# Frame-to-frame video attention with split-precision matmuls, batch normalisation and residual add

A Trainium2 kernel in raw Bass, and a series of changes to it. Each change is traced through the code, then its result is given.

Each video has eight frames and seven attention steps, and a step is cut into eight strips of 128 query rows, giving 56 slots that the engines walk in a software pipeline. The tensor engine computes scores, the `z` and value projections and the attended output; the frames, `z`, the values and the turned probabilities are each split into a high part by ScalarE and a low part by VectorE or GpSimd. VectorE and ScalarE do the softmax, VectorE transposes 32x32 blocks into `Q`, and `carry` moves those blocks between partitions by DMA into `turned` or into the low half of `ps`. Frames live in a three-slot ring `xs` whose low half `landing` receives the DMA, and semaphore counts, most of them built by `nth`, order the hand-overs in the slots. A last phase aggregates the statistics, then scales each attended frame and adds `x`.

## The inputs

The reference program's inputs, by name, type and shape:

~~~text
x: float32 [32, 256, 32, 32]
L0_conv_w1: float32 [256, 256]
L0_conv_b1: float32 [256]
L0_conv_w2: float32 [256, 256]
L0_conv_b2: float32 [256]
L0_conv_w0: float32 [256, 256]
L0_conv_b0: float32 [256]
L0_conv_gamma: float32 [256]
L0_conv_beta: float32 [256]
~~~

## The kernel

This version passes the check below.

~~~python
from contextlib import ExitStack
import numpy as np
import concourse.bass as bass
from concourse import mybir
from concourse.alu_op_type import AluOpType as ALU
ACT = mybir.ActivationFunctionType
F32 = mybir.dt.float32
F32R = mybir.dt.float32r
AX_X = mybir.AxisListType.X
P = 128
T = 8
SBUF_START = 16640
EPS = 1e-5
STEPS = T - 1
STRIPS = 8
SLOTS = STEPS * STRIPS
BLOCK = 32
CARRY = 4
LAG = 8
HEAD = 12
XRING = 3
STAGES = 2
N_STRIP = SLOTS
N_PAIR = SLOTS // 4
N_Z = 2 * STEPS
N_VAL = 4 * T
N_SPLIT = 2 * T
N_OUT = 4 * T
CARRIED = 16 * 16
def nth(v, per_video, index):
    return v * per_video + (index + 1)
def values_frame(k, last=False):
    step, strip = divmod(k, STRIPS)
    if k == SLOTS - 1:
        return None if last else T
    return step + 1 if strip == (STRIPS - 1 if step < 2 else 4) else None
def nth_by_two(v, per_video, index):
    assert per_video % 2 == 0 and index % 2 == 1
    return (v * (per_video // 2) + (index + 1) // 2) * 2
def units_of_slot(k):
    units = [("scores", k)]
    step, strip = divmod(k, STRIPS)
    if strip == STRIPS - 1:
        units += [("z", 2 * (step + 1) + m) for m in range(2)]
    frame = values_frame(k)
    if frame is not None:
        units += [("values", 4 * frame + j) for j in range(4)]
    return units
BUFFERS = 3
UNITS = [u for k in range(SLOTS) for u in units_of_slot(k)]
assert len(UNITS) % BUFFERS == 0
BUFFER = {u: n % BUFFERS for n, u in enumerate(UNITS)}
def before_in_buffer(unit):
    n = UNITS.index(unit) - BUFFERS
    kind, index = UNITS[n]
    return (kind, index) if n >= 0 else (kind, index - {"scores": N_STRIP, "z": N_Z, "values": N_VAL}[kind])
def out_quarter(k):
    step, eighth = divmod(k - LAG, STRIPS)
    return step, eighth // 4, eighth % 4 // 2, eighth % 2 == 1
def out_tiles(k):
    step, half, m, _ = out_quarter(k)
    if step == 0:
        return [(f, 4 * half + 2 * m + f) for f in range(2)]
    if step > 0:
        return [(step + 1, 4 * (step + 1) + 2 * half + m)]
    frame = step + 1 + STEPS
    return [(frame, 4 * frame + 2 * half + m - N_OUT)]
def conv_attention_norm(nc, x, w1, b1, w2, b2, w0, b0, gamma, beta, out):
    N, C, H, W = x.shape
    HW = H * W
    VIDEOS = N // T
    assert C == 2 * P and HW == STRIPS * P and N % T == 0
    SCALE = float(C) ** -0.5
    CW = C + 2
    HALF = HW // 2
    x_d = x.rearrange("n (c p) h w -> n p c (h w)", p=P)
    out_d = out.rearrange("n (c p) h w -> n p c (h w)", p=P)
    attended_d = nc.dram_tensor("attended", (N, P, 2, HW), F32, kind="Internal").ap()
    with ExitStack() as ctx:
        def sem(name):
            return ctx.enter_context(nc.semaphore(name))
        places = {}
        top = [SBUF_START]
        def sb(name, shape, dt, at=None):
            size = int(np.prod(shape[1:])) * 4
            places[name] = top[0] if at is None else at
            if at is None:
                top[0] += -(-size // 32) * 32
            return nc.alloc_sbuf_tensor_at(name, shape, dt, offset=places[name])
        def psum(name, shape):
            return ctx.enter_context(nc.psum_tensor(name, shape, F32))
        stats = sb("stats", [P, 2, 2 * N, 6], F32)
        gamma_c = sb("gamma_c", [P, 2], F32)
        beta_c = sb("beta_c", [P, 2], F32)
        weights_loaded = sem("weights_loaded")
        ident_zero = sem("ident_zero")
        ident_ready = sem("ident_ready")
        prep_mm = sem("prep_mm")
        prep_hi = sem("prep_hi")
        prep_ready = sem("prep_ready")
        x_loaded = sem("x_loaded")
        x_hi = sem("x_hi")
        x_split = sem("x_split")
        scores_done = sem("scores_done")
        max_done = sem("max_done")
        shift_done = sem("shift_done")
        exp_done = sem("exp_done")
        recip_done = sem("recip_done")
        probs_done = sem("probs_done")
        flipped = sem("flipped")
        carried = [sem(f"carried{i}") for i in range(2)]
        turned_hi = sem("turned_hi")
        turned_split = sem("turned_split")
        z_done = sem("z_done")
        z_hi = sem("z_hi")
        z_split = sem("z_split")
        values_done = sem("values_done")
        values_hi = sem("values_hi")
        values_split = sem("values_split")
        out_done = sem("out_done")
        out_copied = sem("out_copied")
        stats_done = sem("stats_done")
        out_stored = [sem(f"out_stored{i}") for i in range(STAGES)]
        xs = sb("xs", [P, XRING, 2, 2, HW], F32R)
        zs = sb("zs", [P, 2, 2, HW], F32R)
        vs = sb("vs", [P, 2, 2, STRIPS, C], F32R)
        ps = sb("ps", [P, 2, 2, HALF // BLOCK, STRIPS, BLOCK], F32R)
        Q = sb("Q", [P, 2, P // BLOCK, 2, STRIPS, BLOCK], F32)
        turned = sb("turned", [P, 2 * P // BLOCK, STRIPS, BLOCK], F32)
        probs = sb("probs", [P, HW], F32)
        stage = sb("stage", [P, STAGES, HALF], F32)
        mh = sb("mh", [P, 2, C], F32R)
        ml = sb("ml", [P, 2, C], F32R)
        wvh = sb("wvh", [P, 2, CW], F32R)
        wvl = sb("wvl", [P, 2, CW], F32R)
        r_bias = sb("r_bias", [P, 1], F32)
        b0_c = sb("b0_c", [P, 2], F32)
        u_c = sb("u_c", [P, 2], F32)
        b1_c = sb("b1_c", [P, 2], F32)
        b2_c = sb("b2_c", [P, 2], F32)
        ident = sb("ident", [P, P], F32)
        r_all = sb("r_all", [P, T, STRIPS], F32)
        negmax = sb("negmax", [P, 2], F32)
        shift = sb("shift", [P, 2], F32)
        total = sb("total", [P, 2], F32)
        inverse = sb("inverse", [P, 2], F32)
        xh, xl = xs[:, :, 0], xs[:, :, 1]
        zh, zl = zs[:, 0], zs[:, 1]
        vh, vl = vs[:, :, 0], vs[:, :, 1]
        ph, pl = ps[:, :, 0], ps[:, :, 1]
        sp = [psum(f"sp{i}", [P, 2, HALF]) for i in range(BUFFERS)]
        op = [psum(f"op{i}", [P, HALF]) for i in range(2)]
        FRAME = 2 * HW * 4
        homes = [("xs", 0), ("xs", 2), ("vs", 0), ("xs", 4), ("zs", 0), ("Q", 0), ("ps", 0), ("ps", 2)]
        RING = len(homes)
        ROUNDS = N // RING
        assert N % RING == 0
        pairs = [sb(f"pair{i}", [P, 2, 2, HW], F32, at=places[name] + k * FRAME) for i, (name, k) in enumerate(homes)]
        moments = sb("moments", [P, 2, 2], F32)
        varied = sb("varied", [P, 2], F32)
        root = sb("root", [P, 2], F32)
        guess = sb("guess", [P, 2], F32)
        error = sb("error", [P, 2], F32)
        gain = sb("gain", [P, 2], F32)
        offset = sb("offset", [P, 2], F32)
        chain = sem("chain")
        var_ready = sem("var_ready")
        root_ready = sem("root_ready")
        affine_ready = sem("affine_ready")
        pair_loaded = [sem(f"pair_loaded{i}") for i in range(RING)]
        pair_scaled = sem("pair_scaled")
        pair_summed = sem("pair_summed")
        pair_stored = [sem(f"pair_stored{i}") for i in range(RING)]
        w1_s, w2_s, w0_s = [sb(name, [P, 2, C], F32, at=places["Q"] + n * 2 * C * 4)
                            for n, name in enumerate(("w1_s", "w2_s", "w0_s"))]
        def strip_of(parts, k):
            blocks = parts.shape[1]
            first = k % 2 + (8 * (k // 2 % 2) if blocks == HALF // BLOCK else 0)
            return parts[:, first:first - k % 2 + 8:2].rearrange("p i j s -> p i (j s)")
        def arrival(k):
            return turned[:] if k // 2 % 2 == 0 else strips_landing[:, (k // 4) % 2]
        landing = sb("landing", [P, XRING, 2, 2, HW], F32, at=places["xs"])[:, :, 1]
        strips_landing = sb("strips_landing", list(ps.shape), F32, at=places["ps"])[:, :, 1]
        def span(a, b):
            return slice(a * P, b * P)
        with nc.Block() as block:
            @block.gpsimd
            def _(pool):
                nc.gpsimd.memset(ident[:], 0.0).then_inc(ident_zero, 1)
                pool.wait_ge(ident_zero, 1)
                nc.gpsimd.affine_select(out=ident[:], in_=ident[:], compare_op=ALU.not_equal, fill=1.0,
                                        base=0, pattern=[[-1, P]], channel_multiplier=1).then_inc(ident_ready, 1)
                def turned_lo_of(v, k):
                    half = (k // 4) % 2
                    pool.wait_ge(turned_hi, nth(v, N_STRIP, k))
                    nc.gpsimd.tensor_tensor(strip_of(pl[:, half], k), strip_of(arrival(k), k),
                                            strip_of(ph[:, half].bitcast(F32), k), ALU.subtract
                                            ).then_inc(turned_split, 1)
                for k in range(CARRY, HEAD):
                    turned_lo_of(0, k - CARRY)
                with pool.Fori(0, VIDEOS - 1) as v:
                    for k in range(HEAD, SLOTS):
                        turned_lo_of(v, k - CARRY)
                    for k in range(HEAD):
                        turned_lo_of(v + 1, k - CARRY)
                for k in range(HEAD, SLOTS + CARRY):
                    turned_lo_of(VIDEOS - 1, k - CARRY)
            @block.sync
            def _(sp_):
                for dst, src in ((w1_s, w1), (w2_s, w2), (w0_s, w0)):
                    sp_.dma_start(dst[:], src.rearrange("(t p) c -> p t c", p=P)).then_inc(weights_loaded, 16)
                with nc.allow_non_contiguous_dma(reason="five columns of 256 numbers"):
                    for dst, src in ((b1_c, b1), (b2_c, b2), (b0_c, b0), (gamma_c, gamma), (beta_c, beta)):
                        sp_.dma_start(dst[:], src.rearrange("(t p) -> p t", p=P)).then_inc(weights_loaded, 16)
                def load_x(v, frame):
                    sp_.dma_start(landing[:, frame % T % XRING], x_d[v * T + frame]).then_inc(x_loaded, 16)
                def carry(v, k):
                    sp_.wait_ge(flipped, nth(v, N_STRIP, k))
                    if k // 2 % 2 == 0 and not (isinstance(v, int) and nth(v, N_STRIP, k - 4) <= 0):
                        sp_.wait_ge(turned_split, nth_by_two(v, N_STRIP, k - 4))
                    to = arrival(k)
                    base = to.shape[1] - 2 * P // BLOCK if k // 2 % 2 else 0
                    for i in range(P // BLOCK):
                        for j in range(P // BLOCK):
                            sp_.dma_start(
                                to[BLOCK * j:BLOCK * (j + 1), base + 2 * i:base + 2 * i + 2],
                                Q[BLOCK * i:BLOCK * (i + 1), k // 2 % 2, j]).then_inc(carried[k // 2 % 2], 16)
                def load_pair(n, i):
                    sp_.dma_start(pairs[i][:, 0], attended_d[n]).then_inc(pair_loaded[i], 16)
                    sp_.dma_start(pairs[i][:, 1], x_d[n]).then_inc(pair_loaded[i], 16)
                def slot(v, k, first=False, last=False, tail=False):
                    step, strip = divmod(k, STRIPS)
                    if not tail:
                        if strip == 0:
                            sp_.wait_ge(z_done, nth(v, N_Z, 2 * step + 1))
                            load_x(v, step + 1)
                        if k % 4 == 1:
                            carry(v, k)
                    _, half, m, second = out_quarter(k)
                    if second and not (first and k < LAG):
                        for frame, tile in out_tiles(k):
                            n = v * T + (frame if tile >= 0 else frame - T)
                            sp_.wait_ge(out_copied, nth(v, N_OUT, tile))
                            sp_.dma_start(attended_d[n][:, m, half * HALF:(half + 1) * HALF],
                                          stage[:, tile % STAGES, :]).then_inc(out_stored[tile % STAGES], 16)
                    if k % 4 == 3 and not tail:
                        carry(v, k)
                    if k == SLOTS - 5 and not last and not tail:
                        sp_.wait_ge(x_hi, nth(v, N_SPLIT, 2 * 7))
                        load_x(v, T)
                for k in range(HEAD):
                    slot(0, k, first=True)
                with sp_.Fori(0, VIDEOS - 1) as v:
                    for k in range(HEAD, SLOTS):
                        slot(v, k)
                    for k in range(HEAD):
                        slot(v + 1, k)
                end = VIDEOS - 1
                left = {
                    STRIPS * 6: [(0, [(z_done, nth(end, N_Z, 2 * 6 + 1))])],
                    SLOTS - 3: [(1, [(values_done, nth(end, N_VAL, 4 * 7 + 3))])],
                    SLOTS: [(2, [(out_done, nth(end, N_OUT, 4 * 6 + 3))]),
                            (3, [(scores_done, VIDEOS * N_STRIP)]), (4, [])],
                    SLOTS + 3: [(5, [(c, VIDEOS * N_PAIR * CARRIED) for c in carried])],
                    SLOTS + 4: [(6, [(out_done, nth(end, N_OUT, 4 * 7 + 1))]), (7, [])],
                }
                for k in range(HEAD, SLOTS + LAG):
                    if k < SLOTS:
                        slot(end, k, last=True)
                    else:
                        slot(VIDEOS, k - SLOTS, tail=True)
                    if k == STRIPS * 6:
                        for s in out_stored:
                            sp_.wait_ge(s, 16 * end * N_OUT // STAGES)
                    for i, waits in left.get(k, []):
                        for done, count in waits:
                            sp_.wait_ge(done, count)
                        load_pair(i, i)
                for s in out_stored:
                    sp_.wait_ge(s, 16 * VIDEOS * N_OUT // STAGES)
                with sp_.Fori(1, ROUNDS) as g:
                    for i in range(RING):
                        sp_.wait_ge(pair_stored[i], 16 * g)
                        load_pair(g * RING + i, i)
            @block.tensor
            def _(pe):
                def product(outs, weights, movings, start=True, stop=True):
                    n = len(weights)
                    for c, (w_hi, w_lo) in enumerate(weights):
                        for w, part in ((w_hi, 0), (w_hi, 1), (w_lo, 0)):
                            for h, o in enumerate(outs):
                                mm = nc.tensor.matmul(o, w, movings[c][h][part],
                                                      start=start and c == 0 and part == 0 and w is w_hi,
                                                      stop=stop and c == n - 1 and w is w_lo)
                    return mm
                pe.wait_ge(weights_loaded, 16 * 8)
                pe.wait_ge(ident_ready, 1)
                for i in range(2):
                    for o in range(2):
                        nc.tensor.matmul(sp[0][:, i, 0:C], w1_s[:, o, span(i, i + 1)], w2_s[:, o, :],
                                         start=o == 0, stop=o == 1)
                for i in range(2):
                    for o in range(2):
                        nc.tensor.transpose(sp[1][:, i, span(o, o + 1)], w0_s[:, o, span(i, i + 1)], ident[:])
                for at, (w, b) in enumerate(((w2_s, b1_c), (w1_s, b2_c))):
                    for m in range(2):
                        for o in range(2):
                            nc.tensor.matmul(op[0][:, 2 * at + m:2 * at + m + 1], w[:, o, span(m, m + 1)],
                                             b[:, o:o + 1], start=o == 0, stop=o == 1)
                for o in range(2):
                    mm = nc.tensor.matmul(op[0][:, 4:5], b1_c[:, o:o + 1].to_broadcast([P, P]),
                                          b2_c[:, o:o + 1], start=o == 0, stop=o == 1)
                mm.then_inc(prep_mm, 1)
                def wait_buffer(v, unit):
                    kind, index = before_in_buffer(unit)
                    if kind == "scores":
                        if not (isinstance(v, int) and nth(v, N_STRIP, index) <= 0):
                            pe.wait_ge(exp_done, nth(v, N_STRIP, index))
                    elif kind == "z":
                        pe.wait_ge(z_split, nth(v, N_Z, index))
                    else:
                        pe.wait_ge(values_split, nth(v, N_VAL, index))
                def scores(v, k):
                    step, strip = divmod(k, STRIPS)
                    key = max(step - 1, 0) % XRING
                    wait_buffer(v, ("scores", k))
                    if strip == 0:
                        pe.wait_ge(z_split, nth(v, N_Z, 2 * step + 1))
                    a = span(strip, strip + 1)
                    halves = [slice(h * HALF, (h + 1) * HALF) for h in range(2)]
                    product([sp[BUFFER["scores", k]][:, h, :] for h in range(2)],
                            [(zh[:, c, a], zl[:, c, a]) for c in range(2)],
                            [[(xh[:, key, c, s], xl[:, key, c, s]) for s in halves] for c in range(2)]
                            ).then_inc(scores_done, 1)
                def make_z(v, frame):
                    for m in range(2):
                        index = 2 * frame + m
                        q = frame % STEPS % XRING
                        wait_buffer(v, ("z", index))
                        pe.wait_ge(x_split, nth(v, N_SPLIT, 2 * (frame if frame < STEPS else T) + 1))
                        halves = [slice(h * HALF, (h + 1) * HALF) for h in range(2)]
                        product([sp[BUFFER["z", index]][:, h, :] for h in range(2)],
                                [(mh[:, c, span(m, m + 1)], ml[:, c, span(m, m + 1)]) for c in range(2)],
                                [[(xh[:, q, c, s], xl[:, q, c, s]) for s in halves] for c in range(2)]
                                ).then_inc(z_done, 1)
                def make_values(v, frame):
                    q = frame % T % XRING
                    for j in range(4):
                        index = 4 * frame + j
                        wait_buffer(v, ("values", index))
                        pe.wait_ge(x_split, nth(v, N_SPLIT, 2 * frame + 1))
                        for i in range(2):
                            a = span(2 * j + i, 2 * j + i + 1)
                            mm = product([sp[BUFFER["values", index]][:, i, 0:CW]],
                                         [(xh[:, q, c, a], xl[:, q, c, a]) for c in range(2)],
                                         [[(wvh[:, c, :], wvl[:, c, :])] for c in range(2)])
                        mm.then_inc(values_done, 1)
                def attend(v, k):
                    step, half, m, second = out_quarter(k)
                    for frame, tile in out_tiles(k):
                        if not second:
                            if m == 0:
                                pe.wait_ge(turned_split, nth(v, N_STRIP, STRIPS * step + 4 * half + 3))
                                pe.wait_ge(values_split, nth(v, N_VAL, 4 * (step + 1) + 3 if step >= 0 else -1))
                            if not (isinstance(v, int) and nth(v, N_OUT, tile - 2) <= 0):
                                pe.wait_ge(out_copied, nth(v, N_OUT, tile - 2))
                        gs = range(4 * second, 4 * second + 4)
                        mm = product([op[tile % 2][:].rearrange("p (n s) -> p n s", s=BLOCK)],
                                     [(vh[:, frame % 2, g, span(m, m + 1)], vl[:, frame % 2, g, span(m, m + 1)])
                                      for g in gs],
                                     [[(ph[:, half, :, g, :], pl[:, half, :, g, :])] for g in gs],
                                     start=not second, stop=second)
                        if second:
                            mm.then_inc(out_done, 1)
                def slot(v, k, first=False, last=False):
                    step, strip = divmod(k, STRIPS)
                    scores(v, k)
                    if strip == STRIPS - 1 and not (last and step == STEPS - 1):
                        make_z(v, step + 1)
                    if not (first and k < LAG):
                        attend(v, k)
                    frame = values_frame(k, last)
                    if frame is not None:
                        make_values(v, frame)
                pe.wait_ge(prep_ready, 1)
                make_z(-1, STEPS)
                make_values(-1, T)
                for k in range(HEAD):
                    slot(0, k, first=True)
                with pe.Fori(0, VIDEOS - 1) as v:
                    for k in range(HEAD, SLOTS):
                        slot(v, k)
                    for k in range(HEAD):
                        slot(v + 1, k)
                for k in range(HEAD, SLOTS):
                    slot(VIDEOS - 1, k, last=True)
                for k in range(LAG):
                    attend(VIDEOS, k)
            @block.scalar
            def _(act):
                act.dma_start(landing[:, 0], x_d[0]).then_inc(x_loaded, 16)
                act.wait_ge(prep_mm, 1)
                nc.scalar.activation(mh[:], sp[0][:, :, 0:C], ACT.Copy, scale=SCALE).then_inc(prep_hi, 1)
                nc.scalar.activation(wvh[:, :, 0:C], sp[1][:, :, 0:C], ACT.Copy).then_inc(prep_hi, 1)
                def split_x(v, frame, c):
                    q = frame % T % XRING
                    act.wait_ge(x_loaded, 16 * nth(v, T, frame))
                    nc.scalar.activation(xh[:, q, c, :], landing[:, q, c, :], ACT.Copy).then_inc(x_hi, 1)
                def values_hi_of(v, frame):
                    for j in range(4):
                        act.wait_ge(values_done, nth(v, N_VAL, 4 * frame + j))
                        nc.scalar.activation(vh[:, frame % 2, 2 * j:2 * j + 2, :],
                                             sp[BUFFER["values", 4 * frame + j]][:, :, 0:C],
                                             ACT.Copy).then_inc(values_hi, 1)
                def z_hi_of(v, index):
                    for m in range(2):
                        act.wait_ge(z_done, nth(v, N_Z, index + m))
                        nc.scalar.activation(zh[:, m, :], sp[BUFFER["z", index + m]][:].rearrange("p a b -> p (a b)"),
                                             ACT.Identity, bias=u_c[:, m:m + 1]).then_inc(z_hi, 1)
                def turned_hi_of(v, k):
                    act.wait_ge(carried[k // 2 % 2], CARRIED * nth(v, N_PAIR, k // 4))
                    if k % 4 == 0 and not (isinstance(v, int) and v == 0 and k + CARRY - 1 < LAG):
                        act.wait_ge(out_done, nth(v, N_OUT, out_tiles(k + CARRY - 1)[-1][1]))
                    nc.scalar.activation(strip_of(ph[:, (k // 4) % 2], k), strip_of(arrival(k), k), ACT.Copy
                                         ).then_inc(turned_hi, 1)
                def copy_out(v, k):
                    _, _, m, second = out_quarter(k)
                    if second:
                        for _, tile in out_tiles(k):
                            act.wait_ge(out_done, nth(v, N_OUT, tile))
                            if not (isinstance(v, int) and nth(v, N_OUT, tile - STAGES) <= 0):
                                act.wait_ge(out_stored[tile % STAGES],
                                            16 * (v * (N_OUT // STAGES) + (tile - tile % STAGES) // STAGES))
                                act.wait_ge(stats_done, nth(v, N_OUT, tile - STAGES))
                            for r in range(2):
                                copy = nc.scalar.activation(
                                    stage[:, tile % STAGES, span(2 * r, 2 * r + 2)].rearrange(
                                        "p (k i s) -> p i k s", k=2, s=BLOCK),
                                    op[tile % 2][:, span(2 * r, 2 * r + 2)].rearrange(
                                        "p (i k s) -> p i k s", k=2, s=BLOCK),
                                    ACT.Identity, bias=b0_c[:, m:m + 1])
                            copy.then_inc(out_copied, 1)
                def slot(v, k, first=False, last=False):
                    step, strip = divmod(k, STRIPS)
                    act.wait_ge(shift_done, nth(v, N_STRIP, k))
                    if not (first and k < 1):
                        act.wait_ge(flipped, nth(v, N_STRIP, k - 1))
                    nc.scalar.activation(probs[:], sp[BUFFER["scores", k]][:].rearrange("p a b -> p (a b)"),
                                         ACT.Exp, bias=shift[:, k % 2:k % 2 + 1],
                                         accum_out=total[:, k % 2:k % 2 + 1]).then_inc(exp_done, 1)
                    if strip == STRIPS - 1 and not (last and step == STEPS - 1):
                        z_hi_of(v, 2 * (step + 1))
                    if not (first and k < CARRY):
                        turned_hi_of(v, k - CARRY)
                    if not (first and k < LAG):
                        copy_out(v, k)
                    frame = values_frame(k, last)
                    if frame is not None:
                        values_hi_of(v, frame)
                    if strip in (1, 2):
                        split_x(v, step + 1, strip - 1)
                    if k in (SLOTS - 3, SLOTS - 2) and not last:
                        split_x(v, T, k - (SLOTS - 3))
                for c in range(2):
                    split_x(0, 0, c)
                z_hi_of(-1, 2 * STEPS)
                values_hi_of(-1, T)
                for k in range(HEAD):
                    slot(0, k, first=True)
                with act.Fori(0, VIDEOS - 1) as v:
                    for k in range(HEAD, SLOTS):
                        slot(v, k)
                    for k in range(HEAD):
                        slot(v + 1, k)
                for k in range(HEAD, SLOTS):
                    slot(VIDEOS - 1, k, last=True)
                for k in range(LAG):
                    if k < CARRY:
                        turned_hi_of(VIDEOS, k - CARRY)
                    copy_out(VIDEOS, k)
                act.wait_ge(var_ready, 1)
                nc.scalar.activation(root[:], varied[:], ACT.Sqrt).then_inc(root_ready, 1)
                act.wait_ge(affine_ready, 1)
                def scale(n, i, g):
                    act.wait_ge(pair_loaded[i], 32 * (g + 1))
                    for c in range(2):
                        nc.scalar.activation(pairs[i][:, 0, c, :], pairs[i][:, 0, c, :], ACT.Identity,
                                             bias=offset[:, c:c + 1], scale=gain[:, c:c + 1]).then_inc(pair_scaled, 1)
                def store(n, i):
                    act.wait_ge(pair_summed, 2 * (n + 1))
                    act.dma_start(out_d[n], pairs[i][:, 0]).then_inc(pair_stored[i], 16)
                scale(0, 0, 0)
                for i in range(1, RING):
                    scale(i, i, 0)
                    store(i - 1, i - 1)
                with act.Fori(1, ROUNDS) as g:
                    for i in range(RING):
                        store(g * RING + i - 1, (i - 1) % RING)
                        scale(g * RING + i, i, g)
                store(N - 1, RING - 1)
                for i in range(RING):
                    act.wait_ge(pair_stored[i], 16 * ROUNDS)
            @block.vector
            def _(dve):
                nc.vector.memset(wvh[:, :, CW - 1:CW].bitcast(F32), 0.0)
                nc.vector.memset(wvl[:, :, CW - 1:CW].bitcast(F32), 0.0)
                dve.wait_ge(prep_mm, 1)
                nc.vector.tensor_scalar(u_c[:], op[0][:, 0:2], SCALE, None, ALU.mult)
                nc.vector.tensor_scalar(r_bias[:], op[0][:, 4:5], SCALE, None, ALU.mult)
                for j in range(2):
                    nc.vector.tensor_scalar(wvh[:, j, C:C + 1], op[0][:, 2 + j:3 + j], SCALE, None, ALU.mult
                                            ).then_inc(prep_hi, 1)
                dve.wait_ge(prep_hi, 4)
                for j in range(2):
                    nc.vector.scalar_tensor_tensor(out=wvl[:, j, C:C + 1], in0=op[0][:, 2 + j:3 + j], scalar=SCALE,
                                                   in1=wvh[:, j, C:C + 1].bitcast(F32), op0=ALU.mult, op1=ALU.subtract)
                nc.vector.scalar_tensor_tensor(out=ml[:], in0=sp[0][:, :, 0:C], scalar=SCALE, in1=mh[:].bitcast(F32),
                                               op0=ALU.mult, op1=ALU.subtract)
                nc.vector.tensor_tensor(wvl[:, :, 0:C], sp[1][:, :, 0:C], wvh[:, :, 0:C].bitcast(F32),
                                        ALU.subtract).then_inc(prep_ready, 1)
                def split_x(v, frame, c):
                    q = frame % T % XRING
                    dve.wait_ge(x_hi, nth(v, N_SPLIT, 2 * frame + c))
                    nc.vector.tensor_tensor(xl[:, q, c, :], landing[:, q, c, :], xh[:, q, c, :].bitcast(F32),
                                            ALU.subtract).then_inc(x_split, 1)
                def values_of(v, frame):
                    for j in range(4):
                        values = sp[BUFFER["values", 4 * frame + j]]
                        dve.wait_ge(values_hi, nth(v, N_VAL, 4 * frame + j))
                        nc.vector.tensor_scalar(r_all[:, frame % T, 2 * j:2 * j + 2], values[:, :, C], r_bias[:], None,
                                                ALU.add)
                        nc.vector.tensor_tensor(vl[:, frame % 2, 2 * j:2 * j + 2, :], values[:, :, 0:C],
                                                vh[:, frame % 2, 2 * j:2 * j + 2, :].bitcast(F32),
                                                ALU.subtract).then_inc(values_split, 1)
                def z_lo_of(v, index):
                    for m in range(2):
                        dve.wait_ge(z_hi, nth(v, N_Z, index + m))
                        nc.vector.scalar_tensor_tensor(
                            out=zl[:, m, :], in0=sp[BUFFER["z", index + m]][:].rearrange("p a b -> p (a b)"),
                            scalar=u_c[:, m:m + 1], in1=zh[:, m, :].bitcast(F32), op0=ALU.add,
                            op1=ALU.subtract).then_inc(z_split, 1)
                def statistics(v, k):
                    _, half, m, second = out_quarter(k)
                    if second:
                        for frame, tile in out_tiles(k):
                            n = (v * T + (frame if tile >= 0 else frame - T)) * 2 + half
                            dve.wait_ge(out_copied, nth(v, N_OUT, tile))
                            nc.vector.bn_stats(stats[:, m, n, :], stage[:, tile % STAGES, :]).then_inc(stats_done, 1)
                def slot(v, k, first=False, last=False):
                    step, strip = divmod(k, STRIPS)
                    two = slice(k % 2, k % 2 + 1)
                    r = r_all[:, step, strip:strip + 1]
                    dve.wait_ge(scores_done, nth(v, N_STRIP, k))
                    nc.vector.tensor_reduce(negmax[:, two], sp[BUFFER["scores", k]][:].rearrange("p a b -> p (a b)"),
                                            AX_X, ALU.max, negate=True).then_inc(max_done, 1)
                    if strip == 0:
                        dve.wait_ge(values_split, nth(v, N_VAL, 4 * step + 3))
                    dve.wait_ge(max_done, nth(v, N_STRIP, k))
                    nc.vector.scalar_tensor_tensor(out=shift[:, two], in0=negmax[:, two], scalar=r, in1=r,
                                                   op0=ALU.subtract, op1=ALU.add).then_inc(shift_done, 1)
                    dve.wait_ge(exp_done, nth(v, N_STRIP, k))
                    nc.vector.reciprocal(inverse[:, two], total[:, two]).then_inc(recip_done, 1)
                    dve.wait_ge(recip_done, nth(v, N_STRIP, k))
                    nc.vector.tensor_scalar(probs[:], probs[:], inverse[:, two], None, ALU.mult).then_inc(probs_done, 1)
                    dve.wait_ge(probs_done, nth(v, N_STRIP, k))
                    if not (isinstance(v, int) and nth(v, N_PAIR, k // 4 - 1) <= 0):
                        dve.wait_ge(carried[k // 2 % 2], CARRIED * nth(v, N_PAIR, k // 4 - 1))
                    nc.vector.transpose(Q[:, k // 2 % 2, :, k % 2].rearrange("p jj j s -> p j jj s"), probs[:]
                                        ).then_inc(flipped, 1)
                    if strip == STRIPS - 1 and not (last and step == STEPS - 1):
                        z_lo_of(v, 2 * (step + 1))
                    if not (first and k < LAG):
                        statistics(v, k)
                    frame = values_frame(k, last)
                    if frame is not None:
                        values_of(v, frame)
                    if strip in (1, 2):
                        split_x(v, step + 1, strip - 1)
                    if k in (SLOTS - 3, SLOTS - 2) and not last:
                        split_x(v, T, k - (SLOTS - 3))
                for c in range(2):
                    split_x(0, 0, c)
                z_lo_of(-1, 2 * STEPS)
                values_of(-1, T)
                for k in range(HEAD):
                    slot(0, k, first=True)
                with dve.Fori(0, VIDEOS - 1) as v:
                    for k in range(HEAD, SLOTS):
                        slot(v, k)
                    for k in range(HEAD):
                        slot(v + 1, k)
                for k in range(HEAD, SLOTS):
                    slot(VIDEOS - 1, k, last=True)
                for k in range(LAG):
                    statistics(VIDEOS, k)
                links = [0]
                def link(ins):
                    links[0] += 1
                    ins.then_inc(chain, 1)
                    dve.wait_ge(chain, links[0])
                dve.wait_ge(stats_done, VIDEOS * N_OUT)
                for c in range(2):
                    link(nc.vector.bn_aggr(moments[:, c, :], stats[:, c, :, :].rearrange("p n s -> p (n s)")))
                nc.vector.tensor_scalar(varied[:], moments[:, :, 1], EPS, None, ALU.add).then_inc(var_ready, 1)
                dve.wait_ge(root_ready, 1)
                link(nc.vector.reciprocal(guess[:], root[:]))
                for _ in range(2):
                    link(nc.vector.tensor_tensor(error[:], guess[:], guess[:], ALU.mult))
                    link(nc.vector.tensor_tensor(error[:], error[:], varied[:], ALU.mult))
                    link(nc.vector.tensor_scalar(error[:], error[:], -0.5, 1.5, ALU.mult, ALU.add))
                    link(nc.vector.tensor_tensor(guess[:], guess[:], error[:], ALU.mult))
                link(nc.vector.tensor_tensor(gain[:], guess[:], gamma_c[:], ALU.mult))
                link(nc.vector.tensor_tensor(error[:], gain[:], moments[:, :, 0], ALU.mult))
                nc.vector.tensor_tensor(offset[:], beta_c[:], error[:], ALU.subtract).then_inc(affine_ready, 1)
                with dve.Fori(0, ROUNDS) as g:
                    for i in range(RING):
                        for c in range(2):
                            dve.wait_ge(pair_scaled, 2 * (g * RING + i) + c + 1)
                            nc.vector.tensor_tensor(pairs[i][:, 0, c, :], pairs[i][:, 0, c, :], pairs[i][:, 1, c, :],
                                                    ALU.add).then_inc(pair_summed, 1)
_INS = ["x", "L0_conv_w1", "L0_conv_b1", "L0_conv_w2", "L0_conv_b2", "L0_conv_w0", "L0_conv_b0", "L0_conv_gamma",
        "L0_conv_beta"]
def kernel(**inputs):
    import numpy as _np
    import concourse.bacc as _bacc
    from concourse import mybir as _mybir
    from concourse.bass_utils import run_bass_kernel_spmd as _run
    nc = _bacc.Bacc("TRN2", target_bir_lowering=False, num_devices=1)
    arrays, args = {}, []
    for name in _INS:
        a = _np.ascontiguousarray(inputs[name])
        arrays[f"in_{name}_dram"] = a
        args.append(nc.dram_tensor(f"in_{name}_dram", a.shape, _mybir.dt.from_np(a.dtype), kind="ExternalInput").ap())
    y = nc.dram_tensor("out_0_dram", inputs["x"].shape, _mybir.dt.float32, kind="ExternalOutput").ap()
    conv_attention_norm(nc, *args, y)
    r = _run(nc, [arrays], core_ids=[0])
    return r.results[0]["out_0_dram"]
~~~

## The check

Each version is built for the chip and then run in the instruction-level simulator with its race detector on. The run must end, and the outputs must be finite and agree with the reference within bounds. A version can fail by a data race (a PSUM bank conflict among them), a semaphore race, a deadlock, NaN or inf, wrong values, a read of memory that it has not written, or a refusal by the build. The simulator fills memory that was never written with NaN and refuses most reads of bytes that still belong to an earlier tile.

## Change 1, to the kernel above

~~~diff
--- before.py
+++ after.py
@@ -231,9 +231,6 @@
                 def slot(v, k, first=False, last=False, tail=False):
                     step, strip = divmod(k, STRIPS)
                     if not tail:
-                        if strip == 0:
-                            sp_.wait_ge(z_done, nth(v, N_Z, 2 * step + 1))
-                            load_x(v, step + 1)
                         if k % 4 == 1:
                             carry(v, k)
                     _, half, m, second = out_quarter(k)
@@ -243,11 +240,16 @@
                             sp_.wait_ge(out_copied, nth(v, N_OUT, tile))
                             sp_.dma_start(attended_d[n][:, m, half * HALF:(half + 1) * HALF],
                                           stage[:, tile % STAGES, :]).then_inc(out_stored[tile % STAGES], 16)
-                    if k % 4 == 3 and not tail:
-                        carry(v, k)
                     if k == SLOTS - 5 and not last and not tail:
                         sp_.wait_ge(x_hi, nth(v, N_SPLIT, 2 * 7))
                         load_x(v, T)
+                    if strip == STRIPS - 1 and not (last and step == STEPS - 1) and not tail:
+                        sp_.wait_ge(z_done, nth(v, N_Z, 2 * (step + 1) + 1))
+                        load_x(v, step + 2 if step < STEPS - 1 else T + 1)
+                    if k % 4 == 3 and not tail:
+                        carry(v, k)
+                sp_.wait_ge(x_hi, 1)
+                load_x(0, 1)
                 for k in range(HEAD):
                     slot(0, k, first=True)
                 with sp_.Fori(0, VIDEOS - 1) as v:
~~~

The change issues the load of the next frame into `landing` at the last strip of a step instead of at strip 0 of the following step, with frame 1 loaded up front, and puts the `k % 4 == 3` carry after it. Two things are to be checked: whether the `z_done` wait covers every read of the `xs` slot being refilled, and whether that wait can be met before `carry(v, k)` runs.

The wait asks for the second product of `make_z(v, step + 1)`, which the tensor queue holds after `scores(v, k)` of strip 7. Through step 5, frame `step + 2` refills slot `(step + 2) % 3`; from step 1 on its holder is frame `step - 1`, last read by this step's `scores`. At step 0 the holder is the previous video's frame 5, and at step 6, where frame `T + 1` refills slot 1, it is frame 7, read by `make_values` at k = 52. The Trainium skill's page "TensorE: Matmul & The Clock Gate" says matmuls complete in program order, so the count covers these reads. The `make_values` calls behind `make_z` at k = 7, 15 and 55 read slots 1, 2 and 0, while the loads fill 2, 0 and 1.

`make_z` needs `exp_done` of strip k - 1 for its buffer and `x_split` of frame `step + 1` (of `T` at step 6), split earlier in the step. That split also proves the preceding load landed, keeping `x_loaded` exact. The stores ahead need ScalarE's slot k, whose newest carry is `carry(v, k - 4)`. Nothing before the load waits for `carry(v, k)`.

Verdict: it passes the check.

Result: the version passed the check.

## Change 2, on top of change 1

~~~diff
--- before.py
+++ after.py
@@ -245,7 +245,7 @@
                         load_x(v, T)
                     if strip == STRIPS - 1 and not (last and step == STEPS - 1) and not tail:
                         sp_.wait_ge(z_done, nth(v, N_Z, 2 * (step + 1) + 1))
-                        load_x(v, step + 2 if step < STEPS - 1 else T + 1)
+                        load_x(v, step + 2)
                     if k % 4 == 3 and not tail:
                         carry(v, k)
                 sp_.wait_ge(x_hi, 1)
~~~

The change makes the load at the last strip of every step ask for frame `step + 2`, dropping the separate case `T + 1` for the final step. Two things are to be checked: whether ring slot 1 holds the next video's frame 1 when its `split_x` runs, and whether the load at `k == SLOTS - 1` writes a `landing` slot whose `xl` no later product still needs.

At step 6 `step + 2` is 8, and `frame % T % XRING` turns that into ring slot 0 with the next video's frame 0, already loaded under `k == SLOTS - 5`. In the first video `x_loaded` stands at 144 after that load, and the repeat raises it to 160, the count `split_x` awaits for the next video's frame 1. Slot 1 would then still hold the low part of frame 7, so wrong values would follow. That split, though, runs in slot 1 of the next video.

The load itself is issued earlier, at k = 55. There the tensor queue runs `scores`, `make_z(v, 7)`, `attend` and then `make_values(v, T)`, with q = 0, whose products take `xl[:, q, c, a]` as a stationary operand. On the sync queue the `out_copied` waits cover `attend`, and the `z_done` wait, 16 in the first video, covers `make_z`. Both counts can be reached before `make_values` has finished its reads. `landing` is the same bytes as `xl`, so the DMA writes slot 0 with no order against those matmul reads: a data race.

Verdict: it fails with a data race.

Result: the version failed with a data race.

~~~text
RaceCondition: Single-core race (core 0)
WRITE(landing_93) without proper synchronization with prior op READ(xs_52) which is PE instruction #1941, but this WRITE is only synchronized with PE instructions through #1938. The current op is SDMA packets on HWDGE queue of SP (qSPDynamicHW) engines 0,1,2,3,4,5,6,7,8,9,10,11,12,13,14,15 (#476 on engine 0).
Prior Instruction I-4452 :  PE Matmult out=[dt.float32@sp2_set:[[1024, 128], [1, 258]]] in=[dt.float32r@wvh_62_set:[[516, 128], [1, 258]], dt.float32r@xs_52_set+2048:[[12288, 128], [1, 128]]] start_tensor_calc=False stop_tensor_calc=False tile_size=(128, 128) tile_position=(0, 0) 
[cut]
~~~

## Change 3, on top of change 1

~~~diff
--- before.py
+++ after.py
@@ -240,6 +240,8 @@
                             sp_.wait_ge(out_copied, nth(v, N_OUT, tile))
                             sp_.dma_start(attended_d[n][:, m, half * HALF:(half + 1) * HALF],
                                           stage[:, tile % STAGES, :]).then_inc(out_stored[tile % STAGES], 16)
+                    if k % 4 == 3 and not tail:
+                        carry(v, k)
                     if k == SLOTS - 5 and not last and not tail:
                         sp_.wait_ge(x_hi, nth(v, N_SPLIT, 2 * 7))
                         load_x(v, T)
@@ -452,8 +454,9 @@
                                          accum_out=total[:, k % 2:k % 2 + 1]).then_inc(exp_done, 1)
                     if strip == STRIPS - 1 and not (last and step == STEPS - 1):
                         z_hi_of(v, 2 * (step + 1))
-                    if not (first and k < CARRY):
+                    if k % 2 == 0 and not (first and k < CARRY):
                         turned_hi_of(v, k - CARRY)
+                        turned_hi_of(v, k - CARRY + 1)
                     if not (first and k < LAG):
                         copy_out(v, k)
                     frame = values_frame(k, last)
@@ -477,8 +480,9 @@
                 for k in range(HEAD, SLOTS):
                     slot(VIDEOS - 1, k, last=True)
                 for k in range(LAG):
-                    if k < CARRY:
+                    if k < CARRY and k % 2 == 0:
                         turned_hi_of(VIDEOS, k - CARRY)
+                        turned_hi_of(VIDEOS, k - CARRY + 1)
                     copy_out(VIDEOS, k)
                 act.wait_ge(var_ready, 1)
                 nc.scalar.activation(root[:], varied[:], ACT.Sqrt).then_inc(root_ready, 1)
~~~

The change adds a `carry(v, k)` at `k % 4 == 3` directly after the output stores and has ScalarE call `turned_hi_of` for two strips in each even slot. Two things are to be checked: whether the `out_done` wait at `k % 4 == 0` still protects `ph` from both writes, and whether `carried[1]` rises by exactly `CARRIED` for each pair of strips.

For a strip j with `k % 4 == 0`, `turned_hi_of` waits `out_done` of the last tile in `out_tiles(k + CARRY - 1)`, that is slot j + 3, where `attend` last reads this half of `ph` for the previous step. In slot j + 4 the wait stands ahead of strips j and j + 1, and j + 2 and j + 3 follow in slot j + 6 on ScalarE's in-order queue. This place holds.

One `carry` issues 16 DMAs of 16, which is 256, or `CARRIED`. The version it starts from already calls `carry(v, k)` at the end of `slot` when `k % 4 == 3`, so slot 3 now carries twice, with no store or frame load between. Both calls wait only `flipped` >= 4, because the odd pair skips the `turned_split` wait. Both write the same blocks of `strips_landing[:, 0]` from the same bank of `Q`. The second set waits for nothing on `carried[1]`, and the Trainium skill's page "DMA: Bandwidth & Descriptors" says one queue does not order two writes. The writes race, and `carried[1]` gains 512 per pair.

Verdict: it fails with a data race.

Result: the version failed with a data race.

~~~text
RaceCondition: Single-core race (core 0)
WRITE(strips_landing_94) without proper synchronization with prior op WRITE(strips_landing_94) that updates carried1 to 16, but this WRITE only waited on carried1 >= 0. Both are SDMA packets (numbered per (queue, engine) ring, over the whole run, in the order their producers registered them): prior is packets on HWDGE queue of SP (qSPDynamicHW) engines 0,1,2,3,4,5,6,7,8,9,10,11,12,13,14,15 (#25 on engine 0); current is packets on HWDGE queue of SP (qSPDynamicHW) engines 0,1,2,3,4,5,6,7,8,9,10,11,12,13,14,15 (#41 on engine 0): same ring (engine 0), but no packet from #25 up to (not including) # [cut]
[cut]
~~~

## Change 4, on top of change 1

~~~diff
--- before.py
+++ after.py
@@ -452,8 +452,9 @@
                                          accum_out=total[:, k % 2:k % 2 + 1]).then_inc(exp_done, 1)
                     if strip == STRIPS - 1 and not (last and step == STEPS - 1):
                         z_hi_of(v, 2 * (step + 1))
-                    if not (first and k < CARRY):
+                    if k % 2 == 0 and not (first and k < CARRY):
                         turned_hi_of(v, k - CARRY)
+                        turned_hi_of(v, k - CARRY + 1)
                     if not (first and k < LAG):
                         copy_out(v, k)
                     frame = values_frame(k, last)
@@ -477,8 +478,9 @@
                 for k in range(HEAD, SLOTS):
                     slot(VIDEOS - 1, k, last=True)
                 for k in range(LAG):
-                    if k < CARRY:
+                    if k < CARRY and k % 2 == 0:
                         turned_hi_of(VIDEOS, k - CARRY)
+                        turned_hi_of(VIDEOS, k - CARRY + 1)
                     copy_out(VIDEOS, k)
                 act.wait_ge(var_ready, 1)
                 nc.scalar.activation(root[:], varied[:], ACT.Sqrt).then_inc(root_ready, 1)
~~~

The change has ScalarE call `turned_hi_of` for strips `k - CARRY` and `k - CARRY + 1` together in each even slot, where it called it for one strip in every slot. Two things are to be checked: whether the `carried` wait covers the strip now turned one slot earlier, and whether the `out_done` wait at `k % 4 == 0` precedes every write into a half of `ph` still being read.

Strips k - 4 and k - 3 with k even share `k // 2 % 2` and `k // 4`, so both calls wait the same semaphore for the same count; strips 2 and 3, for example, both ask `carried[1]` >= 256. `carry(v, k - 3)` sends both strips, since each slice of `Q` it copies keeps the two-strip axis, and its 16 DMAs add 256. The even strip already needed that count in slot k, so the odd strip adds no new dependency and no circle.

For j a multiple of 4, the half of `ph` that strips j to j + 3 fill is last read for the previous step by `attend` in slot j + 3. `turned_hi_of(v, j)` waits `out_done` of the last tile of `out_tiles(j + 3)`. Strips j and j + 1 now follow that wait in slot j + 4, and j + 2 and j + 3 in slot j + 6, all on ScalarE's strict FIFO. `turned_hi` still rises in strip order, as GpSimd's `nth(v, N_STRIP, k)` counts it. The drain at k = 0 and 2 turns strips -4 to -1, so all four remaining strips are covered.

Verdict: it passes the check.

Result: the version passed the check.

## Change 5, to the kernel above

~~~diff
--- before.py
+++ after.py
@@ -248,6 +248,13 @@
                     if k == SLOTS - 5 and not last and not tail:
                         sp_.wait_ge(x_hi, nth(v, N_SPLIT, 2 * 7))
                         load_x(v, T)
+                    if strip == STRIPS - 1 and not (last and step == STEPS - 1) and not tail:
+                        sp_.wait_ge(z_done, nth(v, N_Z, 2 * (step + 1) + 1))
+                        load_x(v, step + 2)
+                    if k % 4 == 3 and not tail:
+                        carry(v, k)
+                sp_.wait_ge(x_hi, 1)
+                load_x(0, 1)
                 for k in range(HEAD):
                     slot(0, k, first=True)
                 with sp_.Fori(0, VIDEOS - 1) as v:
~~~

The change adds a load of frame `step + 2` at the last strip of a step, a `carry(v, k)` after it at `k % 4 == 3`, and a load of frame 1 before the first slot. Two things are to be checked: whether `x_loaded` rises by 16 exactly once per frame that `split_x` waits for, and whether `carried[1]` rises by `CARRIED` exactly once per pair of strips.

ScalarE's first DMA gives `x_loaded` 16 for frame 0. After `sp_.wait_ge(x_hi, 1)` the sync queue issues `load_x(0, 1)` into ring slot 1. Then `slot(0, 0)` reaches the `strip == 0` branch, still in place, waits `z_done` >= 2 and issues `load_x(0, 1)` again. That `z_done` count comes from `make_z(-1, STEPS)`, which waits `x_split` 2, the split of frame 0, so it proves only 16 on `x_loaded`. The first transfer of frame 1 may still be writing when the second starts on the same bytes: a data race.

Frame 1 thus adds 32 where `split_x` waits for a total of 32. The Trainium skill's page "DMA: Bandwidth & Descriptors" warns that two DMAs in flight on one semaphore can fill a count between them. A late write would also put raw data over `xl`, which shares `landing`.

The second place is a further fault: the kept and the added `carry(v, k)` both run at `k % 4 == 3`, so `carried[1]` gains 512 per pair against `CARRIED` = 256. That begins in slot 3, after the race in slot 0.

Verdict: it fails with a data race.

Result: the version failed with a data race.

~~~text
RaceCondition: Single-core race (core 0)
WRITE(landing_93) without proper synchronization with prior op WRITE(landing_93) that updates x_loaded to 32, but this WRITE only waited on x_loaded >= 16. Both are SDMA packets (numbered per (queue, engine) ring, over the whole run, in the order their producers registered them): prior is packets on HWDGE queue of SP (qSPDynamicHW) engines 0,1,2,3,4,5,6,7,8,9,10,11,12,13,14,15 (#8 on engine 0); current is packets on HWDGE queue of SP (qSPDynamicHW) engines 0,1,2,3,4,5,6,7,8,9,10,11,12,13,14,15 (#9 on engine 0): same ring (engine 0), but no packet from #8 up to (not including) #9 carries DMB or [cut]
[cut]
~~~

## Change 6, to the kernel above

~~~diff
--- before.py
+++ after.py
@@ -92,9 +92,11 @@
         stats = sb("stats", [P, 2, 2 * N, 6], F32)
         gamma_c = sb("gamma_c", [P, 2], F32)
         beta_c = sb("beta_c", [P, 2], F32)
+        products_loaded = sem("products_loaded")
         weights_loaded = sem("weights_loaded")
         ident_zero = sem("ident_zero")
         ident_ready = sem("ident_ready")
+        columns_loaded = sem("columns_loaded")
         prep_mm = sem("prep_mm")
         prep_hi = sem("prep_hi")
         prep_ready = sem("prep_ready")
@@ -207,11 +209,15 @@
                     turned_lo_of(VIDEOS - 1, k - CARRY)
             @block.sync
             def _(sp_):
-                for dst, src in ((w1_s, w1), (w2_s, w2), (w0_s, w0)):
-                    sp_.dma_start(dst[:], src.rearrange("(t p) c -> p t c", p=P)).then_inc(weights_loaded, 16)
-                with nc.allow_non_contiguous_dma(reason="five columns of 256 numbers"):
-                    for dst, src in ((b1_c, b1), (b2_c, b2), (b0_c, b0), (gamma_c, gamma), (beta_c, beta)):
+                for dst, src in ((w1_s, w1), (w2_s, w2)):
+                    sp_.dma_start(dst[:], src.rearrange("(t p) c -> p t c", p=P)).then_inc(products_loaded, 16)
+                sp_.dma_start(w0_s[:], w0.rearrange("(t p) c -> p t c", p=P)).then_inc(weights_loaded, 16)
+                with nc.allow_non_contiguous_dma(reason="columns of 256 numbers"):
+                    for dst, src in ((b1_c, b1), (b2_c, b2)):
                         sp_.dma_start(dst[:], src.rearrange("(t p) -> p t", p=P)).then_inc(weights_loaded, 16)
+                    sp_.dma_start(landing[:, 0], x_d[0]).then_inc(x_loaded, 16)
+                    for dst, src in ((b0_c, b0), (gamma_c, gamma), (beta_c, beta)):
+                        sp_.dma_start(dst[:], src.rearrange("(t p) -> p t", p=P)).then_inc(columns_loaded, 16)
                 def load_x(v, frame):
                     sp_.dma_start(landing[:, frame % T % XRING], x_d[v * T + frame]).then_inc(x_loaded, 16)
                 def carry(v, k):
~~~

The change spreads the eight parameter loads over `products_loaded`, `weights_loaded` and `columns_loaded`, and adds a load of `x_d[0]` into `landing[:, 0]` on the sync queue. Two things are to be checked: whether `x_loaded` receives exactly 16 for frame 0 across the sync and scalar queues, and whether the increments on `weights_loaded` reach the `16 * 8` that the tensor block waits for.

The scalar block opens with `act.dma_start(landing[:, 0], x_d[0]).then_inc(x_loaded, 16)`, with no wait ahead of it. The sync block now issues the same transfer after five parameter loads, also with no wait. Two queues therefore write `landing[:, 0]`, and only a waited semaphore could order them. Neither waits on `x_loaded`, so the two writes race.

Frame 0 brings `x_loaded` to 32, while `split_x(0, 0, c)` waits for 16, which both transfers can fill together before either has landed. The source bytes agree, but `landing` shares memory with `xl`, so a late write can replace the low part after VectorE's subtraction. The total of 32 also equals the count awaited for frame 1.

`weights_loaded` now gets 16 each from `w0_s`, `b1_c` and `b2_c`, 48 in all, against `pe.wait_ge(weights_loaded, 16 * 8)`, which is 128. The tensor block would stop there, with ScalarE and VectorE at `prep_mm` and the sync queue at `z_done`. That deadlock is a second fault; the race comes first, because neither DMA stands behind any of these waits in its queue.

Verdict: it fails with a data race.

Result: the version failed with a data race.

~~~text
RaceCondition: Single-core race (core 0)
WRITE(landing_93) without proper synchronization with prior op WRITE(landing_93) that updates x_loaded to 16, but this WRITE only waited on x_loaded >= 0. Both are SDMA packets (numbered per (queue, engine) ring, over the whole run, in the order their producers registered them): prior is packets on HWDGE queue of Activation (qActDynamicHW) engines 0,1,2,3,4,5,6,7,8,9,10,11,12,13,14,15 (#0 on engine 0); current is packets on HWDGE queue of SP (qSPDynamicHW) engines 0,1,2,3,4,5,6,7,8,9,10,11,12,13,14,15 (#5 on engine 0): different DMA queues, and nothing but a waited semaphore orders packets acr [cut]
[cut]
~~~
